# A change to a kernel

A Trainium2 kernel in raw Bass. Each change is traced through the code before it is run; then its result is given, and at the end why.

## The inputs

From the reference program:

~~~python
kernel_name = 'mk_macaron_d1_jaxref_r8_0da64a'
_drawn_inputs = setup_inputs
def setup_inputs(seed: int=0):
    np.random.seed(seed)
    _w = jnp.asarray
    def _L0_attn_setup():
        import jax, jax.numpy as jnp
        import numpy as np
        BATCH, SEQ, D_EMBED, N_HEADS, D_HEAD = (1, 256, 128, 16, 64)
        MASK_VAL = 10000000000.0
        key = jax.random.key(seed)
        ks = jax.random.split(key, 5)
        s = 1.0 / np.sqrt(D_EMBED).astype(np.float32)
        return {'x': jax.random.normal(ks[0], (BATCH, SEQ, D_EMBED), jnp.float32), 'W_Q': jax.random.normal(ks[1], (N_HEADS, D_HEAD, D_EMBED), jnp.float32) * s, 'W_K': jax.random.normal(ks[2], (N_HEADS, D_HEAD, D_EMBED), jnp.float32) * s, 'W_V': jax.random.normal(ks[3], (N_HEADS, D_HEAD, D_EMBED), jnp.float32) * s, 'W_O': jax.random.normal(ks[4], (N_HEADS, D_EMBED, D_HEAD), jnp.float32) * s}
    _L0_attn_in = _L0_attn_setup()
    def _L0_ffn_setup():
        import jax, jax.numpy as jnp
        import numpy as np
        NEG_INF = jnp.float32(-1000000000.0)
        def _router(x, Wr, br, top_k=2):
            logits = jnp.einsum('bsd,de->bse', x, Wr) + br
            _, top_idx = jax.lax.top_k(logits, top_k)
            num_experts = logits.shape[-1]
            mask = jnp.any(top_idx[..., None] == jnp.arange(num_experts), axis=-2)
            sparse_logits = jnp.where(mask, logits, NEG_INF)
            weights = jax.nn.softmax(sparse_logits, axis=-1)
            return (weights, top_idx, mask)
        key = jax.random.key(seed)
        ks = jax.random.split(key, 8)
        B, S, D, E, H = (4, 256, 128, 8, 512)
        sd = 1.0 / np.sqrt(D)
        sh = 1.0 / np.sqrt(H)
        x = jax.random.normal(ks[0], (B, S, D), dtype=jnp.float32)
        Wr = jax.random.normal(ks[1], (D, E), dtype=jnp.float32) * sd
        br = jnp.zeros((E,), dtype=jnp.float32)
        W1 = jax.random.normal(ks[2], (E, D, H), dtype=jnp.float32) * sd
        b1 = jnp.zeros((E, H), dtype=jnp.float32)
        W2 = jax.random.normal(ks[3], (E, H, D), dtype=jnp.float32) * sh
        b2 = jnp.zeros((E, D), dtype=jnp.float32)
        return {'x': x, 'Wr': Wr, 'br': br, 'W1': W1, 'b1': b1, 'W2': W2, 'b2': b2}
    _L0_ffn_in = _L0_ffn_setup()
    _d = {'L0_attn_x': _L0_attn_in['x'], 'L0_attn_W_Q': _L0_attn_in['W_Q'], 'L0_attn_W_K': _L0_attn_in['W_K'], 'L0_attn_W_V': _L0_attn_in['W_V'], 'L0_attn_W_O': _L0_attn_in['W_O'], 'L0_ffn_Wr': _L0_ffn_in['Wr'], 'L0_ffn_br': _L0_ffn_in['br'], 'L0_ffn_W1': _L0_ffn_in['W1'], 'L0_ffn_b1': _L0_ffn_in['b1'], 'L0_ffn_W2': _L0_ffn_in['W2'], 'L0_ffn_b2': _L0_ffn_in['b2']}
    _x0 = _d['L0_attn_x']
    _d['L0_attn_x'] = jax.random.normal(jax.random.fold_in(jax.random.key(seed), 1), (8, 512, 128), dtype=_x0.dtype)
    del _x0
    return _d
def setup_inputs(seed=0):
    import zlib
    import numpy as np
    out = dict(_drawn_inputs(seed))
    spreads = {'L0_ffn_br': (0.0, 0.1), 'L0_ffn_b1': (0.0, 0.1), 'L0_ffn_b2': (0.0, 0.1)}
    factors = {}
    for name, (base, spread) in spreads.items():
        noise = np.random.default_rng([zlib.crc32(name.encode()), seed]).standard_normal(out[name].shape)
        drawn = base * np.exp(spread * noise) if base else spread * noise
        out[name] = jnp.asarray(drawn.astype(out[name].dtype))
    for name, factor in factors.items():
        out[name] = (out[name] * factor).astype(out[name].dtype)
    return out
~~~

## The kernel

This version passes the check below. Parts that the changes do not touch are left out, as marked.

~~~python
import concourse.bass as bass
from concourse import mybir
from contextlib import ExitStack
def macaron_block_kernel(
    nc: bass.Bass,
    x: bass.AP,
    w_q: bass.AP,
    w_k: bass.AP,
    w_v: bass.AP,
    w_o: bass.AP,
    w_r: bass.AP,
    b_r: bass.AP,
# ... lines 13 to 17 left out
):
# ... lines 19 to 25 left out
    P = 128
    BATCH, SEQ, D = x.shape
    HEADS, DH, _ = w_q.shape
# ... lines 29 to 33 left out
    EXPERTS, _, HIDDEN = w_1.shape
# ... lines 35 to 78 left out
    TABLES = [[(0, EARLY, range(0, 2)), (EARLY, EARLY + ORDERED, range(2, SEEN[-1])), (EARLY + ORDERED, NTS[0], range(SEEN[-1], BATCH))],
# ... lines 80 to 93 left out
    with ctx:
# ... lines 95 to 98 left out
        ident = sb("ident", [P, P])
# ... lines 100 to 169 left out
        WIDE = max(len(batches) for _, batches in UNITS) * QT
# ... lines 171 to 260 left out
        psum = ctx.enter_context(nc.psum_tensor("psum", [P, 8, 512], fp32))
        bank = [psum[:, i, :] for i in range(8)]
# ... lines 263 to 272 left out
        wt_ps, wt_hi_ready, wt_lo_ready = sem("wt_ps"), sem("wt_hi_ready"), sem("wt_lo_ready")
# ... lines 274 to 285 left out
        places_taken = sem("places_taken")
# ... lines 287 to 348 left out
        def number_of(engine, table, n, most_it_can_be):
            _, values = nc.values_load_multi_w_load_instructions(
# ... lines 351 to 355 left out
        def starts_table(f, n):
            return n in [n0 for n0, _, _ in TABLES[f]]
        def table_of(f, n):
            return [n0 <= n < n1 for n0, n1, _ in TABLES[f]].index(True)
# ... lines 360 to 370 left out
        def first_unit(g):
            return [g in batches for _, batches in UNITS[:U1]].index(True)
# ... lines 373 to 378 left out
        LONG, SHORT, SIDES = bank[0:2], bank[2:4], bank[4:6]
        RING_A, RING_B, RING_C, O_BANK = bank[4:8]
        Q_BANK, K_BANK = bank[2:4]
        XT_BANK, AUX = bank[2], bank[3]
        WT_BANKS = [bank[0], bank[1], bank[2]]
        LOGIT_BANKS = [bank[5], bank[2], bank[5]]
        H_BANKS = [(bank[0], bank[1]), (bank[4], bank[5])]
        Y_BANKS = [bank[6], bank[7]]
        RANKS0, FACTS0 = AUX[:, 0:64], AUX[:, 64:64 + 2 * LAST]
        TAKEN = bank[4][:, 256:256 + EXPERTS]
# ... lines 389 to 411 left out
        def _(sp):
# ... lines 413 to 427 left out
            def blank_ends(f, first, experts):
                _, values = nc.values_load_multi_w_load_instructions(
# ... lines 430 to 513 left out
        def _(pool):
            pool.memset(ident[:, :], 0.0).then_inc(ident_zero, 1)
            pool.memset(ones[:, :], 1.0)
            pool.wait_ge(ident_zero, 1)
            pool.affine_select(out=ident[:, :], in_=ident[:, :], compare_op=ALU.not_equal, fill=1.0, base=0,
# ... lines 519 to 644 left out
        def _(act):
# ... lines 646 to 665 left out
            def prepare_bias():
                act.wait_ge(bias_ps, 1)
                act.activation(b1_t[:, :], bank[5][:, 0:EXPERTS * CHUNKS], ACT.Copy).then_inc(bias_ready, 1)
# ... lines 669 to 777 left out
            def turned_rows(g):
                take_rows(g, bank[6 + g % 2])
# ... lines 780 to 803 left out
        def _(dve):
# ... lines 805 to 813 left out
            def go_on(work, steps=1):
                for n, _ in enumerate(work):
                    if n + 1 == steps:
                        return
            def finish(work):
                for _ in work:
# ... lines 820 to 830 left out
            def moments(tiles):
# ... lines 832 to 858 left out
                for _ in range(3):
# ... lines 860 to 938 left out
            def place_rows(u, source):
# ... lines 940 to 947 left out
                if f:
                    dve.tensor_tensor(ahead, ahead, source[:, w * EXPERTS:(w + 1) * EXPERTS], ALU.add).then_inc(places_taken, 1)
                else:
                    each = [P, len(batches), EXPERTS]
                    dve.tensor_tensor(reached[:, batches[0] + 1:batches[-1] + 2, :],
                                      source[:, w * EXPERTS:(w + len(batches)) * EXPERTS].rearrange("p (b e) -> p b e", e=EXPERTS),
                                      ahead.rearrange("p (o e) -> p o e", o=1).broadcast_to(each), ALU.add).then_inc(places_taken, 1)
                yield
                dve.wait_ge(places_taken, u + 1)
# ... lines 957 to 977 left out
            def seek_tiles(t):
# ... lines 979 to 992 left out
                dve.tensor_scalar(key_diag[:, :], ident[:, :], key[:, 0:1], None, ALU.mult).then_inc(key_ready, 1)
# ... lines 994 to 1008 left out
            def order_tiles(t, source):
                n0, n1, _ = TABLES[1][t]
# ... lines 1011 to 1028 left out
            def write_table(f, t, fact):
                n0, n1, _ = TABLES[f][t]
# ... lines 1031 to 1046 left out
            def write_second(t, source):
                n0, n1, _ = TABLES[1][t]
                dve.wait_ge(facts_ps, t + 1)
                yield from write_table(1, t, [source[:, 8 + i * NTS[1]:8 + i * NTS[1] + n1 - n0] for i in range(3)])
            def write_first(t):
                n0, n1, _ = TABLES[0][t]
# ... lines 1053 to 1569 left out
            def place_unit(u):
                yield from choose(u)
                yield from weigh(u)
                yield from place_rows(u, bank[4])
# ... lines 1574 to 1594 left out
            side_by_side(chain_of(weigh(2), place_rows(2, bank[4])), split_all())
# ... lines 1596 to 1603 left out
        def _(pe):
            def transpose_rows(g, rows, dst):
                if g >= BATCH:
                    pe.wait_ge(xr_ready, g + 1)
                for t in range(QT):
                    ins = pe.transpose(dst[:, t * P:(t + 1) * P], rows[:, t, 0:D], ident[:, :])
# ... lines 1610 to 1616 left out
            def turn_tokens(g):
                pe.wait_ge(x_loaded[first_unit(g)], 16)
                wait(pe, xt_taken, g - 1)
                transpose_rows(g, xs[:, g * QT:(g + 1) * QT, :], bank[6 + g % 2])
# ... lines 1621 to 1659 left out
            def list_first(t):
                n0, n1, _ = TABLES[0][t]
# ... lines 1662 to 1668 left out
            def prepare_bias():
                rows = EXPERTS * CHUNKS
                pe.transpose(bank[5][:, 0:rows], b1_nat, ident[0:rows, 0:rows]).then_inc(bias_ps, 1)
            def prepare_weights(n):
# ... lines 1673 to 1675 left out
                for a in range(4):
                    j = 4 * (n % 2) + a
                    rows = (wq_nat, wk_nat, wv_nat)[n // 2][:, j, :] if n < 6 else wo_nat[:, 2 * j:2 * j + 2, :].rearrange("e a h -> e (a h)")
                    ins = pe.transpose(WT_BANKS[n % 3][:, a * P:(a + 1) * P], rows, ident[:, :])
# ... lines 1680 to 1684 left out
            def transpose_x(f, n):
# ... lines 1686 to 1691 left out
                for r in range(1 if half(f, n) else R):
                    ins = pe.transpose(XT_BANK[:, r * P:(r + 1) * P], xg[ring_slot(c)][:, r * ROW:r * ROW + D], ident[:, :])
# ... lines 1694 to 1734 left out
            def turn_for_attention(b):
                pe.wait_ge(xa_ready, b + 1)
                for t in range(QT):
                    ins = pe.transpose(RING_A[:, t * P:(t + 1) * P], xa[b % 2][:, t, :], ident[:, :])
# ... lines 1739 to 1811 left out
            def ring_a_taken(i):
# ... lines 1813 to 1819 left out
                if counted(i) is not None:
                    pe.wait_ge(places_taken, U1 + counted(i) + 1)
# ... lines 1822 to 1827 left out
            def transposes(i):
                squares = [(h, k, t) for h in range(2) for k in range(QT) for t in range(k, QT)]
                for g in range(5):
# ... lines 1831 to 1846 left out
                    for n, (h, k, t) in enumerate(squares[4 * g:4 * g + 4]):
                        col = P_COL[t] + k * P
                        ins = pe.transpose(turned_bank(i, g)[:, n * P:(n + 1) * P], probs[i % 2][h][:, col:col + P], ident[:, :])
                    ins.then_inc(pt_ps, 1)
            def attend(i):
                pe.wait_ge(v_ready, QT * (i // V_PAIRS + 1))
                pe.wait_ge(pt_act, PT_ACT * (i + 1))
                pe.wait_ge(pt_dve, PT_DVE * (i + 1))
                for k in range(QT):
                    for h in range(2):
                        m = slice(h * DH, (h + 1) * DH)
                        col = i % V_PAIRS * P + h * DH
                        ins = pe.matmul(RING_C[m, k * P:SEQ], v_sb[i // V_PAIRS % 2][:, k, col:col + DH],
                                        probs_t[:, h * 10 * P + PT_COL[k]:h * 10 * P + PT_COL[k] + SEQ - k * P], start=(k == 0), stop=(k == QT - 1))
                ins.then_inc(z_ps, 1)
            def project_out(i):
                pe.wait_ge(z_ready, i + 1)
                wait(pe, o_added, i // PAIRS)
                for t in range(QT):
                    ins = pe.matmul(O_BANK[:, t * D:(t + 1) * D], z_sb[:, t * P:(t + 1) * P], wo_t[:, pair_cols(i)],
                                    start=(i % PAIRS == 0 and t == 0), stop=(i % PAIRS == PAIRS - 1), skip_group_check=True)
                ins.then_inc(o_ps, 1)
            def attention():
                project_k(0)
                project_q(0)
                for c in range(QT - 1):
                    if c > 1:
                        pe.wait_ge(v_ready, c - 1)
                    project_v(c, (RING_A, RING_B)[c % 2])
                for i in range(STEPS):
                    b, s = divmod(i, PAIRS)
                    pe.wait_ge(qk_lo_ready, 2 * (i + 1))
                    scores(i, 3).then_inc(s_ps, 1)
                    scores(i, 2).then_inc(s_ps, 1)
                    pe.wait_ge(v_ready, min(i + QT - 1, STEPS))
                    if i > 0:
                        ring_a_taken(i - 1)
                    scores(i, 1)
                    scores(i, 0).then_inc(s_ps, 1)
                    if i > 1:
                        project_out(i - 2)
                    if i > 0:
                        pe.wait_ge(exp_done, S_USES * i)
                        transposes(i - 1)
                    pe.wait_ge(max_ready, S_USES * i + 2)
                    if i + 1 < STEPS:
                        project_k(i + 1)
                    pe.wait_ge(max_ready, S_USES * (i + 1))
                    if i + QT - 1 < STEPS:
                        project_v(i + QT - 1, RING_B)
                    if i + 1 < STEPS:
                        wait(pe, pt_act, PT_ACT * i)
                        project_q(i + 1)
                    else:
                        transpose_x(1, 0)
                    if s == TURN_STEP and b + 1 < BATCH:
                        turn_for_attention(b + 1)
                    if b > 0 and s == route_step(b):
                        transpose_rows(BATCH + b - 1, rows_of(U1 + b - 1), RING_A)
                    if b == BATCH - 1 and s == LIST_STEP:
                        list_tiles(0, RING_A[:, P:])
                    if b > 0 and s == route_step(b) + 1:
                        logits(BATCH + b - 1, RING_A, 0)
                    if counted(i) is not None:
                        count(U1 + counted(i), RING_A)
                    if b == BATCH - 1 and s == KEY_STEP:
                        spread_keys(0, RING_A)
                    if b == BATCH - 1 and s == ORDER_STEP:
                        order_tiles(0, RING_A)
                    if i > 0:
                        attend(i - 1)
                pe.wait_ge(max_ready, S_USES * STEPS)
                up(1, 0)
                know(1, 0)
                pe.wait_ge(exp_done, S_USES * STEPS)
                transposes(STEPS - 1)
                project_out(STEPS - 2)
                spread_keys(1, AUX)
                know(1, 1)
                transpose_x(1, 1)
                attend(STEPS - 1)
# ... lines 1928 to 1947 stand in the diff
            list_first(0)
            count_early()
            first_logits(4)
            first_logits(5)
            turn_tokens(6)
# ... lines 1953 to 1961 stand in the diff
            pe.wait_ge(logits_taken, U1)
            pe.wait_ge(router_w_loaded, 32)
            prepare_bias()
            pe.wait_ge(places_taken, U1)
            pe.wait_ge(wt_hi_ready, 8)
# ... lines 1967 to 1972 stand in the diff
_INS = ["L0_attn_x", "L0_attn_W_Q", "L0_attn_W_K", "L0_attn_W_V", "L0_attn_W_O", "L0_ffn_Wr", "L0_ffn_br",
        "L0_ffn_W1", "L0_ffn_b1", "L0_ffn_W2", "L0_ffn_b2"]
_OUTS = [((8, 512, 128), "float32")]
def kernel(**inputs):
    import numpy as _np
    import concourse.bacc as _bacc
    from concourse import mybir as _mybir
    from concourse.bass_utils import run_bass_kernel_spmd as _run
    nc = _bacc.Bacc("TRN2", target_bir_lowering=False, num_devices=1)
    arrays, args = {}, []
    for name in _INS:
        a = _np.ascontiguousarray(inputs[name])
        arrays[f"in_{name}_dram"] = a
        args.append(nc.dram_tensor(f"in_{name}_dram", a.shape, _mybir.dt.from_np(a.dtype), kind="ExternalInput").ap())
    for i, (shape, dtype) in enumerate(_OUTS):
        dt = _mybir.dt.from_np(_np.dtype(dtype))
        args.append(nc.dram_tensor(f"out_{i}_dram", shape, dt, kind="ExternalOutput").ap())
    macaron_block_kernel(nc, *args)
    r = _run(nc, [arrays], core_ids=[0])
    return r.results[0]["out_0_dram"]
~~~

## The check

Each version is built for the chip and then run in the instruction-level simulator with its race detector on. The run must end, and the outputs must be finite and agree with the reference within bounds. A version can fail by a data race, a semaphore race, a deadlock, NaN or inf, wrong values, a read of memory that it has not written, or a refusal by the build. The simulator fills memory that was never written with NaN and refuses most reads of bytes that still belong to an earlier tile.

## Change 1, to the kernel above

~~~diff
--- before.py
+++ after.py
@@ -1928,20 +1928,28 @@
             def place_unit(u):
                 wait(pe, places_taken, u)
                 count(u, bank[4])
+            def keep_running(times, spare=bank[0]):
+                for _ in range(times):
+                    pe.matmul(spare[:, 0:P], ident[:, :], ident[:, :], start=True, stop=True)
             pe.wait_ge(ident_ready, 1)
+            keep_running(4)
             pe.wait_ge(wr_loaded, 16)
             pe.matmul(AUX[:, 3 * P:3 * P + EXPERTS], ones[:, :], wr_sb[:, :], start=True, stop=True).then_inc(centre_ps, 1)
+            keep_running(2)
             turn_tokens(0)
             turn_tokens(1)
             pe.wait_ge(centred, 1)
             first_logits(0)
             first_logits(1)
+            keep_running(4)
             turn_tokens(2)
             turn_tokens(3)
+            keep_running(4)
             pe.wait_ge(const_ready, 2)
             place_unit(0)
             first_logits(2)
             turn_tokens(4)
+            keep_running(3)
             order_early()
             first_logits(3)
             turn_tokens(5)
@@ -1953,9 +1961,12 @@
             first_logits(6)
             turn_tokens(7)
             first_logits(7)
+            keep_running(8)
             place_unit(1)
             for n in range(3):
                 prepare_weights(n)
+            pe.wait_ge(places_taken, 2)
+            keep_running(12, bank[4])
             place_unit(2)
             for n in range(3, 8):
                 prepare_weights(n)
@@ -1967,6 +1978,7 @@
             pe.wait_ge(wt_lo_ready, 6)
             pe.wait_ge(bias_ready, 1)
             pe.wait_ge(w2_loaded, 32)
+            keep_running(16)
             experts(0)
             attention()
             experts(1)
~~~

### Trace

1. The diff, hunk by hunk.
 - `keep_running(times, spare=bank[0])`: new PE helper; matmul of `ident` by `ident` into `spare[:, 0:P]`, no increment.
 - Bursts of 4, 2, 4, 4, 3 in the opening, all on bank[0].
 - A burst of 8 on bank[0] before `place_unit(1)`.
 - A new `pe.wait_ge(places_taken, 2)`, then 12 matmuls into bank[4], before `place_unit(2)`.
 - A burst of 16 on bank[0] after the final preparation waits, before `experts(0)`.

2. Is the matmul legal? Both operands are `ident[:, :]`, [128,128] in SBUF, already an operand of every transpose. The output is 128 fp32 columns, 512 bytes at the start of a 2 KiB bank, on 128 partitions. K=128, M=128, N=128 fit the array. `bank` is a list of PSUM views built before the PE function, so the default argument resolves. Operands and shape are legal.

3. Is `ident` written by then? Pool zeroes it, waits on `ident_zero`, then runs the `affine_select`. PE executes `pe.wait_ge(ident_ready, 1)` immediately before the first burst. The increment of `ident_ready` is in the omitted lines, but the unchanged transposes depend on the same semaphore. No printed line rewrites `ident`; `dve.tensor_scalar(key_diag...)` only reads it.

4. Opening bursts on bank[0]: does another engine access it, or does it hold a live value?
 - `turn_tokens(g)` uses `bank[6 + g % 2]`: g=0 gives 6, g=1 gives 7, g=7 gives 7.
 - The centre matmul uses AUX, which is bank[3], columns 384 onward.
 - `LOGIT_BANKS` are 5, 2, 5. `RANKS0` and `FACTS0` are in bank[3]; `TAKEN` is in bank[4].
 - `place_unit(u)` counts into bank[4].
 None of these is bank[0]. The printed names on it are LONG, `WT_BANKS[0]` and `H_BANKS[0]`, used for attention, weight preparation and experts. The bodies of `order_early` and `count_early` are left out, so their banks rest on those names.

5. The burst of 8, then weights. `prepare_weights(0)` writes bank[0], n=1 bank[1], n=2 bank[2]. The burst is issued ahead of n=0 on the same engine. The Trainium skill says matmuls start and complete in program order, so n=0 transposes overwrite columns 0:128 after the burst. ACT or DVE readers wait for n=0's own signal. The burst adds no increment, so `wt_ps` counts are unchanged.

6. Does `start=True` break an accumulation? It clears the bank's has_written bits, not its data. An open group in the same bank would overwrite its sum. In bank[0] only transposes follow. In bank[4], `place_unit(1)` has issued its complete count before the burst, and `place_unit(2)` begins afterwards. No group straddles either burst on the printed lines.

7. The bank[4] burst: could DVE still be reading unit 1's counts? `place_rows(1, bank[4])` reads `source[:, w * EXPERTS:...]` in the tensor_tensor that ends `.then_inc(places_taken, 1)`. Counts run: unit 0 gives 1, unit 1 gives 2. PE now waits for 2. Could the omitted tail after `dve.wait_ge(places_taken, u + 1)` read `source` again? `ring_a_taken` uses `pe.wait_ge(places_taken, U1 + counted(i) + 1)` to release RING_A, the source of such a count, before `scores` rewrites it. That matches the increment being the last read, so the added wait closes this pair.

8. `TAKEN`, bank[4] columns 256 onward, shares the physical bank. Its writer and reader are in omitted lines. Disjoint columns would not excuse a simultaneous read. However, `count_early()` comes before `place_unit(1)`, which already writes bank[4] earlier than the burst. A DVE read preceding `place_rows(1)` in the queue is covered by value 2. An ACT read is not visible, which leaves some residue.

9. Can the new wait deadlock? `place_unit(2)` already starts with `wait(pe, places_taken, u)` for u=2, with no PE instruction between apart from the burst. The unit 1 count is issued before `prepare_weights(0..2)`. The wait merely repeats an existing threshold; increments are monotone, so no new cycle arises.

10. The final 16 on bank[0]. n=0, 3, 6 used this bank. `wt_hi_ready` at 8 covers all eight hi readings. `wt_lo_ready` at 6 covers n=0 to 5, the q/k/v rows, hence n=3's lo reading; n=6 is a `wo_nat` one. Both waits stand before the burst. `experts(0)` then writes `H_BANKS` on the same PE queue, after the burst in order, and nothing reads the burst's output.

11. Weighing. Dummy results are never consumed, and no semaphore value moves. The riskiest access is the 12-matmul burst into bank[4]; `pe.wait_ge(places_taken, 2)` closes it against the DVE reads. What remains is an unseen reader of `TAKEN` or an unseen use of bank[0]. The forecast is that this version passes.

Verdict before the run: it passes the check (chance of passing: 85 in 100).

### Result

The version passed the check. It also gave the right result on a Trainium2 chip.

## Why change 1 passed

A near version failed with a data race:

~~~text
PsumBankConflict: PSUM bank conflict (core 0): Activation READ(psum) and the earlier PE WRITE(psum) both use PSUM bank 0, partitions 0-31, and nothing orders them: the earlier instruction is PE instruction #167 and engine Activation is only synchronized with PE instructions through #153.
Prior Instruction I-14525 :  PE Matmult out=[dt.float32@psum_set:[[4096, 128], [1, 128]]] in=[dt.float32@ident_set:[[128, 128], [1, 128]], dt.float32@ident_set:[[128, 128], [1, 128]]] start_tensor_calc=True stop_tensor_calc=True tile_size=(128, 128) tile_position=(0, 0) 
[cut]
~~~

From that version to this one:

~~~diff
--- before.py
+++ after.py
@@ -1966,5 +1966,6 @@
             for n in range(3):
                 prepare_weights(n)
-            keep_running(12)
+            pe.wait_ge(places_taken, 2)
+            keep_running(12, bank[4])
             place_unit(2)
             for n in range(3, 8):
~~~

The easiest place to break is the 12-matmul burst after `prepare_weights(0)` to `prepare_weights(2)`. `WT_BANKS[n % 3]` puts n=0 in bank[0], and another engine then empties it. With a bare `keep_running(12)` the burst also wrote bank[0], with no wait after those transposes. The near version's message shows it: an Activation read and a PE write of `ident` by `ident`, shape [128, 128], both in PSUM bank 0, with Activation synchronized only through PE instruction #153 while the write is #167. The reader is likely the evacuation of the n=0 transposes.

The passing version sends the burst to `bank[4]`, which `WT_BANKS` does not include. That bank holds unit 1's counts, read by `place_rows(1, bank[4])`, whose source-reading `tensor_tensor` ends in `.then_inc(places_taken, 1)`. `pe.wait_ge(places_taken, 2)` therefore holds PE until that read is complete. The rule comes from the message and the PSUM skill page: two engines may not use one bank and quadrant without an order. The last burst returns to bank[0], but after `pe.wait_ge(wt_hi_ready, 8)` and `pe.wait_ge(wt_lo_ready, 6)`.

The trace in hindsight. The forecast was right. Step 7 decided it: value 2 of `places_taken` follows unit 1's read of bank[4]. Step 5 saw that n=0 uses bank[0] but did not draw out why the 12 matmuls had to leave that bank; the near run supplies that. Step 6 is too broad where it says that in bank[0] only transposes follow: after the last burst come `experts(0)` and `attention()`, and `H_BANKS` and `LONG` include bank[0]. Its conclusion, that no open accumulation is broken, is not contradicted by any printed line. No printed line makes another step false. Steps 4 and 8 rested on left-out bodies (`order_early`, `count_early`, the reader of `TAKEN`). Step 7 inferred from `ring_a_taken` that the left-out tail of `place_rows` does not read `source` again. Step 10's reading of what `wt_lo_ready` at 6 counts was a guess, as its increments are not printed. The clean run settles these doubts for the checker, and the chip gave the right result.

To carry over. When dummy matmuls are added to keep PE busy, check for each burst that every other engine's accesses to the chosen PSUM bank, reads and writes, are ordered against the burst (here by a wait before the burst), since unused results still occupy the bank.
